# A change to a kernel

A Trainium2 kernel in raw Bass. Each change is traced through the code before it is run; then its result is given, and at the end why.

## The inputs

From the reference program:

~~~python
kernel_name = 'mk_conv_attn_hybrid_d2_conv_nhwc256_r4_683bda'
~~~

The reference program's inputs, by name, type and shape:

~~~text
x: float32 [16, 16, 16, 64]
L0_conv_Wi: float32 [64, 64]
L0_conv_bi: float32 [64]
L0_conv_Wl: float32 [64, 64]
L0_conv_bl: float32 [64]
L0_conv_Wg: float32 [64, 64]
L0_conv_bg: float32 [64]
L0_conv_Wo: float32 [64, 64]
L0_conv_bo: float32 [64]
L0_conv_gamma: float32 [64]
L0_conv_beta: float32 [64]
L1_attn_w_qkv: float32 [64, 192]
L1_attn_b_qkv: float32 [192]
L1_attn_w_proj: float32 [64, 64]
L1_attn_b_proj: float32 [64]
L1_ffn_W_gat: float32 [64, 16]
L1_ffn_att_src: float32 [4, 4]
L1_ffn_att_dst: float32 [4, 4]
L1_ffn_b_gat: float32 [16]
L1_ffn_ln_gamma: float32 [16]
L1_ffn_ln_beta: float32 [16]
L1_ffn_W1: float32 [4, 64, 128]
L1_ffn_b1: float32 [4, 128]
L1_ffn_W2: float32 [4, 128, 64]
L1_ffn_b2: float32 [4, 64]
L1_ffn_edge_index: int32 [2, 262144]
~~~

## The kernel

This version passes the check below. Parts that the changes do not touch are left out, as marked.

~~~python
from contextlib import ExitStack
import numpy as np
import concourse.bass as bass
from concourse import mybir
F32 = mybir.dt.float32
BF16 = mybir.dt.bfloat16
I32 = mybir.dt.int32
U16 = mybir.dt.uint16
ALU = mybir.AluOpType
ACT = mybir.ActivationFunctionType
AX = mybir.AxisListType
P = 128
B, HH, WW, C = 16, 16, 16, 64
U = 2
NP_ = HH * WW // U
T = B * HH * WW
COLS = T // U
CH = 512
NCH = COLS // CH
HEADS, D = 16, 4
G = 4
TERMS = (0, 0, 1, 0, 1, 2)
TERMS_K = (0, 1, 0, 2, 1, 0)
EPS = 1e-5
VW = D + 1
E_N = 262144
EXP = 4
FF = 128
GF = 16
PER = T // P
BUCKET = PER * T
EC = E_N // P
SEG, SEG_R = 128, 3
CAP = 184
SEG2_R = 5
L1N, L3N = EC // SEG * SEG_R * 8, 8 * SEG2_R * 8
USUAL = 160
LT = CAP // 2
NF = GF + 8
HB, LB, HC = 128, 32, 32
DIG = 1.0
NBLK = EC // HC
BIG = 1e30
N_STORE = 4
MCOLS = 4 + GF + 4 + 1
def shape_constants():
    def bf16_bits(x):
        return (np.ascontiguousarray(x, np.float32).view(np.uint32) >> 16).astype(np.uint16)
# ... lines 49 to 54 left out
    upper = np.tile((r + 1) * f(BUCKET), (P, 1)).astype(f)
    lower = np.tile(r * f(BUCKET), (P, 1)).astype(f)
    cols = np.stack([r * BUCKET, r * PER, r % PER], 1).astype(f)
    cf = np.concatenate([ident, pair, mean, ones3, upper, lower, cols, np.tile(np.arange(PER), (P, 1)).astype(f)], 1)
# ... lines 59 to 69 left out
    jpat = bf16_bits(np.tile(np.repeat(DIG + np.arange(HB), HC), (P, 1)))
    return cf, cb, jpat
def build(nc, a, cf, cb, jpat, out):
    ctx = ExitStack()
    with ctx:
        def sb(name, shape, dt=F32):
            return ctx.enter_context(nc.sbuf_tensor(name, shape, dt))
        def sem(name):
            return ctx.enter_context(nc.semaphore(name))
        psum = ctx.enter_context(nc.psum_tensor("psum", [P, 8, CH], F32))
# ... lines 80 to 91 left out
        def part2(off, n, dt=F32):
            t = arena2[:, off:off + n]
            return t if dt == F32 else t.bitcast(dt)
        cB = part2(15488, 5 * P // 2, BF16)
        def select(side, g2):
            return cB[0:96, (2 * side + g2) * P:(2 * side + g2 + 1) * P]
# ... lines 98 to 101 left out
        BI, BG, BL, GA, BE, BO, BP = range(7)
        NBL, EPSC, DIGC, LASTC, UNREAD = 7, 8, 9, 10, 11
# ... lines 104 to 142 left out
        kept = arena3[:, 3, 0:L1N]
        own = arena3[:, 3, 512:512 + CAP]
        slots = arena3[:, 3, 1024:2048].rearrange("p (s b) -> p s b", s=8)
        cand = work[:, 7, 0:1024].rearrange("p (s q) -> p s q", s=8)
        kept2 = work[:, 7, 1024:1024 + L3N]
        upto = work[:, 8, 0:8 * CAP].rearrange("p (n b l) -> p n b l", n=4, b=2)
        excess = work[:, 8, 8 * CAP:8 * CAP + P]
        kept2_last = kept2.rearrange("p (n e) -> p n e", e=40)[:, :, 39]
        hl2 = part2(14880, EC, BF16).rearrange("p (s c) -> p s c", s=2)
        tail = work[:, 9, COLS - 1536:COLS]
        keys = work[:, 6, 0:CAP]
        dl = work[:, 6, CAP:2 * CAP]
        idx = sb("idx", [P, CAP], I32)
        idt = work[:, 5, 0:CAP].bitcast(I32)
        endf = wqkv[:, 0:CAP]
        endt = cF[0:LT, 3 * P + 1:5 * P + 1].rearrange("p (t b) -> p t b", t=2)
        over = sb("over", [P, 9])
        onehot = work[0:LT, 3:7, :].rearrange("p n (b j) -> p (n b) j", j=PER)
        onehott_all = work[:, 1:3, :].rearrange("p n c -> p (n c)")
        onehott = onehott_all[:, 0:PER * CAP // 2].bitcast(BF16).rearrange("p (b l) -> p b l", l=CAP)
        exs = work[0:LT, 0, 1024:2048]
        dlb = work[:, 6, 2 * CAP:2 * CAP + CAP // 2].bitcast(BF16)
        gath = work[:, 7:10, :].rearrange("p n c -> p (n c)")[:, 0:CAP * NF].rearrange("p (l f) -> p l f", f=NF)
        ft = part2(0, 6144)[0:LT, :].rearrange("p (t f b) -> p t f b", t=2, f=NF)
        wm = part2(6144, 6400)[0:LT, :].rearrange("p (t b f) -> p t b f", t=2, f=MCOLS)
# ... lines 168 to 197 left out
        dcp = part2(14080, 3 * 512 // 2, BF16).rearrange("p (t b q f) -> p t b q f", t=3, q=4, f=4)
        r1, r2 = work[:, 9, 320:320 + CAP], work[:, 0, 256:256 + CAP]
        gone = sb("gone", [P, 4])
        fold = part2(12288, LB)
# ... lines 202 to 207 left out
        tab = nc.dram_tensor("node_rows", [T, NF], F32).ap()
        dld = nc.dram_tensor("edge_nodes", [P, CAP], BF16).ap()
        hld = nc.dram_tensor("digits", [P, 2 * EC], BF16).ap()
        featd = nc.dram_tensor("node_columns", [NF, T], F32).ap()
        sumd = nc.dram_tensor("general_sums", [T, 4 + GF], F32).ap()
        GC = 8
# ... lines 214 to 228 left out
        def overflow(eng):
            eng.wait_ge(many_ready, 1)
            return eng.value_load(many[0:1, 0:1], min_val=0, max_val=1)
# ... lines 232 to 248 left out
        weighed = sem("experts_weighed_by_vector")
        gates_turned, gtok_ready, scaled = (sem(n) for n in ("gates_in_token_rows", "token_gates_copied", "experts_scaled_by_scalar"))
        fold_ready, folded = sem("fold_ready"), sem("counts_folded")
        (slots_ready, slots_turned, over_ready, over_max, idx_ready, dl_turned, dl_used, hb_ready, hb_done, h_ready, h_used,
         cnt_done, f1_ready, hid_done, f2_ready, y_done) = (sem(n) for n in (
             "slots_ready", "slots_turned", "over_ready", "over_max", "idx_ready", "dl_turned", "dl_used", "hb_ready",
             "hb_done", "h_ready", "h_used", "cnt_done", "f1_ready", "hid_done", "f2_ready", "y_done"))
        hl_ready, hl_stored, hl_loaded = sem("digits_ready"), sem("digits_stored"), sem("digits_loaded")
        digits_staged = sem("digits_staged")
        lists_copied, bias_chain, bias_ready = sem("list_columns_copied"), sem("bias_chain"), sem("bias_terms_ready")
        (seg_ready, ft_ready, ft_done, ex2_ready, lg_ready, lg_done, w_ready, sums_ready, mg_in, mg_out, gates_done,
         x2t_ready, final_done, oneh) = (sem(n) for n in (
             "seg_ready", "ft_ready", "ft_done", "ex2_ready", "lg_ready", "lg_done", "w_ready", "sums_ready", "merge_in",
             "merge_exp", "gates_done", "x2t_ready", "final_done", "onehot_done"))
        final_chain = sem("final_chain")
        own_sorted, upto_ready, upto_used = (sem(n) for n in ("own_sorted", "upto_ready", "upto_used"))
        ft_first = sem("first_half_copied")
        counts_taken = sem("counts_taken")
        s_rows = sem("rows_loaded")
        digits_split = sem("digits_split")
        pool_steps = sem("pool_steps")
        last_row, edges_scaled, digits_shifted = sem("last_row_number_set"), sem("edge_ends_scaled"), sem("digits_shifted")
        lg_exp = sem("weights_done")
        rest_zeroed, rest_gathered, lists_gathered = (sem(n) for n in ("rest_zeroed", "rest_gathered", "lists_gathered"))
        vstage_zeroed = sem("vstage_zeroed")
        cand_copied = sem("slots_copied")
        tns_ready, exs_done = sem("chunk_staged"), sem("node_scores_copied")
        gathered = (sem("first_half_gathered"), sem("second_half_gathered"))
        pool_went_on = sem("pool_went_on")
        gch = sem("graph_chain")
        wext_done = sem("wext_done")
        rows_listed = sem("list_rows_ready")
        class Steps:
            def __init__(self, eng, sem):
                self.eng, self.sem, self.n, self.base = eng, sem, 0, 0
            def step(self, ins):
                self.n += 1
                ins.then_inc(self.sem, 1)
            def wait(self):
                self.eng.wait_ge(self.sem, self.base + self.n)
            def link(self, ins):
                self.step(ins)
                self.wait()
        dch = sem("dve_chain")
        chain = [0]
        stacked, STACKED = (sem("first_stacked"), sem("stacked")), (16 * 12, 16 * 12 * (NCH - 1))
        staged = sem("batch_staged")
        def batches(eng, body, between=lambda: None):
            for i in range(4):
                body(i, i % 3, True, i > 0, True)
            with eng.Fori(4, B - 3, 3) as i:
                for k in range(3):
                    body(i + k, (1 + k) % 3, True, True, True)
            between()
            for i in range(B - 3, B):
                body(i, i % 3, True, True, i + 1 < B)
            for i in (B, B + 1):
                body(i, i % 3, False, i == B, False)
        EXPANDS = (1, 3, 6, 7)
        def lagged(i, buf, m, lag):
            behind, k = (2, 8 + m - lag) if m < lag else (1, m - lag)
            exists = not isinstance(i, int) or 0 <= i - behind < B
            return (i - behind, (buf - behind) % 3, k) if exists else None
        def slot_pair(i, m):
            n = 8 * (i - 2) + m
            pair = n // 4 * 3 + n % 4
            return pair if 0 <= n < 8 * (B - 5) and n % 4 < 3 and pair < P // 2 else None
        def later(i, first):
            return not isinstance(i, int) or i > first
        def cs(c):
            return slice(c * CH, (c + 1) * CH)
        gt = gtok.rearrange("p b (u e) -> p (b u) e", e=EXP)
        block = ctx.enter_context(nc.Block())
        def by_node(rows, q):
            return rows[1024 * q:1024 * q + 1024, :].rearrange("(p j) f -> j p f", j=PER)
        @block.sync
        def _(sp):
# ... lines 326 to 354 left out
            for k in range(2):
                sp.wait_ge(hb_done, k + 1)
                sp.dma_start(tab.rearrange("(b n u) f -> n b (u f)", n=NP_, u=U)[:, 8 * k:8 * k + 8, :],
                             hbt.rearrange("p b u f -> p b (u f)")[:, 8 * k:8 * k + 8, :]).then_inc(tab_stored, 16)
            sp.wait_ge(tab_stored, 32)
            for q in range(4):
                sp.dma_start(td[32 * q:32 * q + 32, :, :], by_node(tab, q)).then_inc(td_loaded, 16)
            sp.dma_start(srow[:], tab[T - 1:T, :].broadcast_to([P, NF])).then_inc(td_loaded, 16)
            sp.wait_ge(idx_ready, 1)
            sp.dma_start(dld, dlb).then_inc(dl_stored, 16)
            sp.wait_ge(ln_out, 2 * NCH)
            sp.wait_ge(dl_stored, 16)
            for q in range(4):
                sp.dma_start(onehott[32 * q:32 * q + 32, :, :].rearrange("p b l -> p (b l)"),
                             dld[32 * q:32 * q + 32, :].rearrange("(a p) l -> a (p l)", a=1).broadcast_to([PER, PER * CAP])).then_inc(dlb_loaded, 16)
            for k in range(N_STORE):
                sp.wait_ge(final_done, k + 1)
# ... lines 372 to 375 left out
        def _(pool):
            def largest():
                pool.wait_ge(over_ready, 1)
                pool.partition_all_reduce(over[:, 7:9], over[:, 5:7], P, bass.bass_isa.ReduceOp.max).then_inc(over_max, 1)
            gp = Steps(pool, pool_steps)
            pool.dma_start(bqk[:, :], a["L1_attn_b_qkv"][0:2 * C].rearrange("(c k) -> c k", k=1)).then_inc(s_rows, 16)
# ... lines 382 to 391 left out
            def pool_wait(*waits):
                for sem_, value in waits:
                    pool.wait_ge(sem_, value)
                pool.sem_inc(pool_went_on, 1)
            def body(i, buf, one, two, three):
                if not one:
                    return
                if i > 2:
                    pool.wait_ge(pv_done, i * 8 - 16)
                pool.tensor_copy(vstage[:, buf, :, :, 0:VW], v1[:, bass.ds(i * U, U), :, :]).then_inc(staged, 1)
            def keys_upto(pair):
                if pair == 0:
                    pool.wait_ge(own_sorted, 1)
                if pair >= 4:
                    pool.wait_ge(upto_used, pair - 3)
                for n in range(2):
                    gp.step(pool.tensor_scalar(upto[:, pair % 4, n, :], own, upper[:, 2 * pair + n:2 * pair + n + 1], None, ALU.is_le))
                gp.wait()
                pool.tensor_tensor(upto[:, pair % 4, :, :], upto[:, pair % 4, :, :],
                                   own.rearrange("p (n l) -> p n l", n=1).broadcast_to([P, 2, CAP]), ALU.mult).then_inc(upto_ready, 1)
            for i in range(B):
                body(i, i % 3, True, i > 0, True)
                for m in range(8):
                    pair = slot_pair(i, m)
                    if pair is not None:
                        keys_upto(pair)
            rest = gath[:, USUAL:, :]
            pool.wait_ge(staged, B)
            for n in range(2):
                pool.wait_ge(stacked[n], STACKED[n])
            pool.memset(rest, 0.0).then_inc(rest_zeroed, 1)
            pool.wait_ge(rest_zeroed, 1)
            largest()
            def gather(first, last, done):
                for l in range(first, last):
                    pool.indirect_dma_start(gath[:, l, :], None, tab, bass.IndirectOffsetOnAxis(ap=idx[:, l:l + 1], axis=0)).then_inc(done, 16)
            pool.wait_ge(many_ready, 1)
            longer = pool.value_load(many[0:1, 1:2], min_val=0, max_val=1)
            pool.wait_ge(rows_listed, 1)
            pool.wait_ge(tab_stored, 32)
            gather(0, LT, gathered[0])
            gather(LT, USUAL, gathered[1])
            with pool.If(longer > 0):
                gather(USUAL, CAP, rest_gathered)
                pool.wait_ge(rest_gathered, 16 * (CAP - USUAL))
            pool.memset(over[:, 0:1], 0.0).then_inc(lists_gathered, 1)
            pool.wait_ge(s_rows, 16 * 8)
            with pool.If(overflow(pool) > 0):
                pool.wait_ge(gen_start, 1)
                pool.dma_start(edi, a["L1_ffn_edge_index"][1].rearrange("(p c) -> p c", p=P)).then_inc(ge_loaded, 16)
                pool.dma_start(esi, a["L1_ffn_edge_index"][0].rearrange("(p c) -> p c", p=P)).then_inc(ge_loaded, 16)
                pool.wait_ge(gcol_copied, 2)
                pool.dma_start(featd, columns).then_inc(gcol_stored, 16)
                pool.wait_ge(gcol_stored, 16)
                with pool.Fori(0, T // P, 1) as t:
                    pool_wait((gcounted, t + 1))
                    pool.dma_start(grow, tab[bass.ds(t * P, P), :]).then_inc(grow_loaded, 16)
                    for h in range(4):
                        pool_wait((ghead_done, t * 4 + h + 1))
                        pool.dma_start(score, featd[GF + h:GF + h + 1, :].broadcast_to([P, T])).then_inc(gscore_loaded, 16)
                        for e in range(4):
                            pool_wait((gfeat_done, t * GF + 4 * h + e + 1))
                            pool.dma_start(feat, featd[4 * h + e:4 * h + e + 1, :].broadcast_to([P, T])).then_inc(gfeat_loaded, 16)
                    pool_wait((gsum_ready, t + 1))
                    pool.dma_start(sumd[bass.ds(t * P, P), :], gsum).then_inc(gsum_stored, 16)
                    pool_wait((gsum_stored, t * 16 + 16))
                for q in range(4):
                    pool.dma_start(st_den[32 * q:32 * q + 32, :, :], by_node(sumd, q)[:, :, 0:4]).then_inc(gback_loaded, 16)
                    pool.dma_start(st_num[32 * q:32 * q + 32, :, :], by_node(sumd, q)[:, :, 4:4 + GF]).then_inc(gback_loaded, 16)
        @block.tensor
        def _(pe):
# ... lines 463 to 478 left out
            def layernorm(k):
                src = (inp, x1, x1)[k]
                for c in range(NCH):
                    pe.wait_ge(ln_in, k * NCH + c + 1)
                    pe.matmul(ps[:, c, :], mean64, src[:, cs(c)], start=True, stop=True).then_inc(ln_mean, 1)
                for c in range(NCH):
                    pe.wait_ge(ln_sq, k * NCH + c + 1)
                    pe.matmul(ps[:, 4 + c, :], mean64, sq[:, cs(c)], start=True, stop=True).then_inc(ln_var, 1)
# ... lines 487 to 504 left out
            def expand(i, buf, s):
                if s > 0 or later(i, 0):
                    pe.wait_ge(qke_ready, i * 4 + s)
                if s == 2 and later(i, 2):
                    pe.wait_ge(o_done, i - 2)
                if s == 0 and isinstance(i, int) and i < 2:
                    pe.wait_ge(stacked[i], STACKED[i])
                for g2 in range(2):
                    mm = pe.matmul(ps[:, 7, g2 * 256:(g2 + 1) * 256], select(s // 2, g2), stack[:, s, bass.ds(i * 256, 256)],
                                   start=True, stop=True)
                mm.then_inc(ex_ready, 1)
# ... lines 516 to 531 left out
            def scores(i, buf, h):
                if h == 0:
                    pe.wait_ge(qke_ready, i * 4 + 4)
                if 2 <= h < 4 and later(i, 0):
                    pe.wait_ge(q2_ready, i * 2 - 3 + h)
                if h >= 2 or later(i, 0):
# ... lines 538 to 545 left out
            def keep_busy(bank, n):
                for _ in range(n):
                    pe.matmul(ps[:, bank, :], identb, cB[:, 0:CH], start=True, stop=True)
# ... lines 549 to 563 left out
            def turn_maxima(i, more):
                if more and isinstance(i, int):
                    keep_busy(7, 6)
                pe.wait_ge(mz_ready, i + 1)
                pe.wait_ge(mx_done, (i + 1) * 16 + (2 if more else 0))
                for g in range(G):
                    for qt in range(U):
                        mm = pe.matmul(ps[:, g // 2, (g % 2) * 256 + qt * P:(g % 2) * 256 + (qt + 1) * P],
                                       mz[:, qt, g, :, :].rearrange("p j r -> p (j r)"), identb, start=True, stop=True)
                mm.then_inc(mt_ready, 1)
            def turn_outputs(i, more):
                pe.wait_ge(oe_done, i * 2 + 2)
                pe.wait_ge(qke_ready, i * 4 + 14 if more else 4 * B)
                if later(i, 0):
                    pe.wait_ge(o_done, i)
                for qt in range(U):
                    for g in range(G):
                        first = (qt * G + g) * 4 * VW
                        mm = pe.matmul(ps[:, 7, first:first + 4 * VW], ots[:, g, qt * P:(qt + 1) * P], narrow, start=True, stop=True)
                mm.then_inc(ot_ready, 1)
            def turn_finished(first, last):
                for b in range(first, last):
                    mm = pe.transpose(lo[:, b * P:(b + 1) * P], o[:, b, :, :].rearrange("p u c -> p (u c)"), ident)
                    if b % 4 == 3:
                        mm.then_inc(s_ot, 1)
            def body(i, buf, one, two, three):
                for m in range(8):
                    now, before = lagged(i, buf, m, 2), lagged(i, buf, m, 3)
                    if now:
                        scores_t(*now)
                    if two and m == 1:
                        turn_maxima(i - 1, one)
                    if one and m != 1:
                        scores(i, buf, 2 * m)
                        scores(i, buf, 2 * m + 1)
                    if three and m in EXPANDS and m < 5:
                        expand(i + 1, (buf + 1) % 3, EXPANDS.index(m))
                    if before:
                        pv(*before)
                    if one and m == 1:
                        scores(i, buf, 2)
                        scores(i, buf, 3)
                    if m == 4 and later(i, 1):
                        if not one and not two:
                            turn_finished(0, 4)
                        turn_outputs(i - 2, three)
                    if three and m in EXPANDS and m > 5:
                        expand(i + 1, (buf + 1) % 3, EXPANDS.index(m))
            def turn_slots():
                pe.wait_ge(mx_done, 16 * (B - 3))
                pe.wait_ge(slots_ready, 1)
                for n in range(8):
                    mm = pe.transpose(ps[:, n // 4, (n % 4) * P:(n % 4 + 1) * P], slots[:, n, :], ident)
                mm.then_inc(slots_turned, 1)
                pe.wait_ge(qke_ready, 4 * (B - 3) + 4)
                keep_busy(7, 10)
                pe.wait_ge(cand_copied, 1)
# ... lines 621 to 646 left out
            def up(i, e):
                n = 8 * i + 2 * e
                if e == 0:
                    pe.wait_ge(tns_ready, i + 1)
                    if i == 0:
                        pe.wait_ge(hb_done, 2)
                        pe.wait_ge(bias_ready, 3)
                if n >= 4:
                    pe.wait_ge(hid_done, n - 2)
                for u in range(U):
                    pe.matmul(ps[:, 4 * (e % 2) + u, :], w1[C * u:C * u + C, e, :], tns[C * u:C * u + C, :],
                              start=True, stop=True).then_inc(f1_ready, 1)
            def down(i, m):
                e, u, n = m // 2, m % 2, 8 * i + m
                pe.wait_ge(hid_done, n + 1)
                if m >= 2 or later(i, 0):
                    pe.wait_ge(y_done, n - 1)
                pe.matmul(ps[:, 2 + m % 2, 0:4 * C], b2_ones[0:96], b2_terms[0:96, e:e + 1, :].broadcast_to([96, 4, C]), start=True, stop=False)
                for t in range(4):
                    mm = pe.matmul(ps[:, 2 + m % 2, t * C:(t + 1) * C], hid[:, m % 4, t * P:(t + 1) * P], w2[:, e, :],
                                   start=False, stop=(t == 3))
                mm.then_inc(f2_ready, 1)
            def count(blk, buf, first, last):
                if blk % 8 == 0:
                    pe.wait_ge(low_ready, blk // 8 + 1)
                pe.wait_ge(h_ready, blk + 1)
                low_, base = steps_of_low[blk // 8 % 2], blk % 8 * (HC // 2)
                for k in range(0, HC // 2, 2):
                    mm = pe.matmul(ps[:, 7, :], low_[:, base + k:base + k + 2].rearrange("p k m q -> p (k m q)"), oh[:, buf, 0:HB, 2 * k:2 * k + 4],
                                   start=first and k == 0, stop=last and k == HC // 2 - 2)
                mm.then_inc(h_used, 1)
            def chunk(i, first, last):
                up(i, 0)
                for m in range(8):
                    if m % 2 == 0 and m < 6:
                        up(i, m // 2 + 1)
                    down(i, m)
                    count(i * 16 + 2 * m, 0, first and m == 0, False)
                    count(i * 16 + 2 * m + 1, 1, False, last and m == 7)
            for i in range(NCH):
                chunk(i, i == 0, i == NCH - 1)
            ot_all = onehott_all.bitcast(BF16)
            pe.wait_ge(ex2_ready, 1)
            pe.wait_ge(hid_done, 8 * NCH)
            def expand_scores(t):
                for p in range(32):
                    for part in range(3):
                        mm = pe.matmul(ps[:, 5 + t, p * 16:(p + 1) * 16],
                                       ot_all[:, p * CAP + t * LT:p * CAP + t * LT + P],
                                       dcp[:, part, p, :, :].rearrange("p q f -> p (q f)"), start=(part == 0), stop=(part == 2))
                mm.then_inc(lg_ready, 1)
            expand_scores(0)
            pe.wait_ge(fold_ready, 1)
            pe.wait_ge(cnt_done, 1)
            for q in range(4):
                mm = pe.matmul(ps[32 * q:32 * q + 32, 7, 0:32], fold[:], cnt[:, 32 * q:32 * q + 32], start=True, stop=True)
            mm.then_inc(folded, 1)
            expand_scores(1)
            def turn(t):
                pe.wait_ge(gathered[t], 16 * (LT, USUAL - LT)[t])
                if t:
                    pe.wait_ge(lists_gathered, 1)
                for f in range(NF - 4):
                    mm = pe.transpose(ps[0:LT, f // 4, (f % 4) * P:(f % 4 + 1) * P], gath[:, t * LT:(t + 1) * LT, f], ident)
                mm.then_inc(ft_ready, 1)
            def turn_maxima_of_lists(t):
                pe.wait_ge(seg_ready, t + 1)
                for h in range(4):
                    mm = pe.transpose(ps[0:LT, (7, 5)[t], h * P:(h + 1) * P], mseg[t][:, h, :], ident)
                mm.then_inc(ft_ready, 1)
            def sum_lists(t, quarters_):
                for p in range(32):
                    for q in quarters_:
                        mm = pe.matmul(ps[32 * q:32 * q + 32, (6, 2)[t] + p // 16, (p % 16) * MCOLS:(p % 16 + 1) * MCOLS],
                                       onehot[:, t * P + 32 * q + p, :], wm[:, t, 32 * q + p, :], start=True, stop=True)
                return mm
            pe.wait_ge(y_done, 8 * NCH)
            turn(0)
            pe.wait_ge(counts_taken, 1)
            turn_maxima_of_lists(0)
            pe.wait_ge(ft_first, 1)
            turn(1)
            pe.wait_ge(exs_done, 1)
            turn_maxima_of_lists(1)
            pe.wait_ge(w_ready, 1)
            sum_lists(0, (0, 1, 2, 3)).then_inc(sums_ready, 1)
            pe.wait_ge(w_ready, 2)
            sum_lists(1, (0, 1))
            pe.wait_ge(w_ready, 3)
            sum_lists(1, (2, 3)).then_inc(sums_ready, 1)
            def count_pairs(n, first, last):
                pe.wait_ge(goh_ready, n + 1)
                for c in range(GC):
                    for k in range(8):
                        mm = pe.matmul(ps[:, k, :], ohd[:, c, :], ohs[:, c, k * CH:(k + 1) * CH],
                                       start=first and c == 0, stop=last and c == GC - 1)
                mm.then_inc(goh_used, 1)
            with pe.If(overflow(pe) > 0):
# ... lines 745 to 770 left out
        def _(act):
# ... lines 772 to 806 left out
            def layernorm(k):
                act.activation(bcol[:, UNREAD:UNREAD + 1], bcol[:, EPSC:EPSC + 1], ACT.Ln)
                for c in range(NCH):
                    act.wait_ge(ln_cent, k * NCH + c + 1)
                    act.activation(sq[:, cs(c)], xc[:, cs(c)], ACT.Square).then_inc(ln_sq, 1)
                for c in range(NCH):
                    act.wait_ge(ln_var, k * NCH + c + 1)
                    act.activation(xn[:, cs(c)], ps[:, 4 + c, :], ACT.Ln, bias=bcol[:, EPSC:EPSC + 1]).then_inc(ln_log, 1)
                for c in range(NCH):
                    act.wait_ge(ln_log, k * NCH + c + 1)
                    act.activation(xn[:, cs(c)], xn[:, cs(c)], ACT.Exp, scale=-0.5).then_inc(ln_sd, 1)
# ... lines 818 to 824 left out
            def take(i, buf, s):
                act.wait_ge(ex_ready, i * 4 + s + 1)
                dst = qke[:, buf, s // 2, 2 * (s % 2):2 * (s % 2) + 2, :].rearrange("p g q -> p (g q)")
                if s < 2:
                    act.copy(dst, ps[:, 7, :]).then_inc(qke_ready, 1)
                else:
                    act.activation(dst, ps[:, 7, :], ACT.Identity, bias=ones3).then_inc(qke_ready, 1)
            def body(i, buf, one, two, three):
                for m in range(8):
                    now = lagged(i, buf, m, 2)
                    if now:
# ... lines 836 to 840 left out
                        if n == 4:
# ... lines 842 to 844 left out
                            act.copy(ots[:, 0:2, :].rearrange("p g q -> p (g q)"), ps[:, 6, :]).then_inc(oe_done, 1)
                    if m == 2 and later(i, 1):
                        act.wait_ge(pv_done, (i - 1) * 8)
                        act.copy(ots[:, 2:4, :].rearrange("p g q -> p (g q)"), ps[:, 6, :]).then_inc(oe_done, 1)
                    if three and m in EXPANDS:
                        take(i + 1, (buf + 1) % 3, EXPANDS.index(m))
            for s in range(4):
# ... lines 852 to 860 left out
            def low_steps(half, first):
                if half >= 2 and first == 0:
                    act.wait_ge(h_used, 8 * (half - 1))
                src = hl2[:, 1, 256 * half:256 * half + 256].rearrange("p (k q) -> p k q", q=2)
                for m in range(first, first + 8):
                    ins = act.activation(steps_of_low[half % 2][:, :, m, :], src, ACT.Sign, scale=-1.0, bias=thresholds[:, m:m + 1])
                if first == LB - 8:
                    ins.then_inc(low_ready, 1)
# ... lines 869 to 872 left out
            def hidden(i, m):
                n = 8 * i + m
                if m == 0:
                    if later(i, 0):
                        act.wait_ge(f1_ready, n)
                    act.copy(tns, tn[:, bass.ds(i * CH, CH)]).then_inc(tns_ready, 1)
                act.wait_ge(f1_ready, n + 1)
                if m >= 4 or later(i, 0):
                    act.wait_ge(f2_ready, n - 3)
                act.activation(hid[:, m % 4, :], ps[:, 4 * (m // 2 % 2) + m % 2, :], ACT.Gelu, bias=b1c[:, m // 2:m // 2 + 1]).then_inc(hid_done, 1)
            ybv = yb.rearrange("p (b u) e c -> p b u e c", u=U)
            def expert_out(i, m):
                act.wait_ge(f2_ready, 8 * i + m + 1)
                act.copy(ybv[:, bass.ds(i * 4, 4), m % 2, m // 2, :], ps[:, 2 + m % 2, 0:4 * C].rearrange("p (t c) -> p t c", c=C)).then_inc(y_done, 1)
            def experts(i):
                for m in range(8):
                    hidden(i, m)
                    if m:
                        expert_out(i, m - 1)
                    if 2 * i + m // 4 < 7:
                        low_steps(2 * i + m // 4 + 1, m % 4 * 8)
                expert_out(i, 7)
# ... lines 895 to 900 left out
            def exps(n):
                for k in range(2):
                    act.wait_ge(mg_in, n * 2 + k + 1)
                    act.activation(dtmp[k], dtmp[k], ACT.Exp).then_inc(mg_out, 1)
# ... lines 905 to 908 left out
            def weights(n, t, bs):
                act.wait_ge(lg_done, n)
                act.activation(wm[:, t, bs, 0:4].rearrange("p b h -> p h b"), elog[:, t, :, bs], ACT.Exp).then_inc(lg_exp, 1)
# ... lines 912 to 936 left out
        def _(v):
            def link(ins):
                chain[0] += 1
                ins.then_inc(dch, 1)
                v.wait_ge(dch, chain[0])
# ... lines 942 to 951 left out
            gf = "p b (h e) -> p b h e"
            def rounds(first, last, n, outs, ins_):
                for r in range(first, last):
                    for o_, i_ in zip(outs, ins_):
                        g.step(v.max(o_[:, 8 * r:8 * r + 8], i_))
                    g.wait()
                    if r < n - 1:
                        for o_, i_ in zip(outs, ins_):
                            g.step(v.match_replace(i_, o_[:, 8 * r:8 * r + 8], i_, 0.0))
                        g.wait()
            def sort_runs(first, last):
                rounds(0, SEG_R, SEG_R, [kept[:, 24 * n:24 * n + 24] for n in range(first, last)],
                       [key0[:, SEG * n:SEG * n + SEG] for n in range(first, last)])
            def sort_own(first, last):
                rounds(first, last, CAP // 8, [own], [kept])
            v.wait_ge(s_xt, 1)
# ... lines 968 to 999 left out
            def scans(lam, x, fwd, rev):
                link(v.tensor_copy(laf[:], lam[:]))
                chain[0] += 2
                v.memset(laf[:].rearrange("p (n a) -> p n a", a=16)[:, :, 0:1], 0.0).then_inc(dch, 1)
                v.memset(lam[:].rearrange("p (n a) -> p n a", a=16)[:, :, 15:16], 0.0).then_inc(dch, 1)
                v.wait_ge(dch, chain[0])
                chain[0] += 1
                v.tensor_tensor_scan(fwd[:], laf[:], x[:], 0.0, ALU.mult, ALU.add).then_inc(dch, 1)
                link(v.tensor_tensor_scan(rev[:, ::-1], lam[:, ::-1], x[:, ::-1], 0.0, ALU.mult, ALU.add))
                link(v.tensor_tensor(fwd[:], fwd[:], rev[:], ALU.add))
# ... lines 1010 to 1019 left out
            v.wait_ge(ln_in, NCH)
            def layernorm(k, out, last, aside=lambda: None):
                src = (inp, x1, x1)[k]
                for c in range(NCH):
                    v.wait_ge(ln_mean, k * NCH + c + 1)
                    v.tensor_tensor(xc[:, cs(c)], src[:, cs(c)], ps[:, c, :], ALU.subtract).then_inc(ln_cent, 1)
                aside()
                for c in range(NCH):
                    v.wait_ge(ln_sd, k * NCH + c + 1)
                    last(c, v.tensor_tensor(out[:, cs(c)], xc[:, cs(c)], xn[:, cs(c)], ALU.mult))
            def gated(c, ins):
                link(ins)
                link(v.tensor_scalar(xc[:, cs(c)], xc[:, cs(c)], bcol[:, GA:GA + 1], bcol[:, BE:BE + 1], ALU.mult, ALU.add))
                v.tensor_tensor(xc[:, cs(c)], xc[:, cs(c)], gate[:, cs(c)], ALU.mult).then_inc(s_feat, 1)
            def second_runs():
                sort_runs(4, 8)
                v.wait_ge(digits_shifted, 2)
                v.scalar_tensor_tensor(hl[:, 0, :], ktmp, 512.0, high.bitcast(F32), ALU.mult, ALU.max).then_inc(hl_ready, 1)
# ... lines 1038 to 1044 left out
            def last_runs():
                sort_runs(12, 16)
                g.link(v.reduce_max(over[:, 0:1], kept.rearrange("p (n e) -> p n e", e=24)[:, :, 23], AX.X))
# ... lines 1048 to 1071 left out
            def bucket_slots(pair):
                v.wait_ge(upto_ready, pair + 1)
                g.step(v.max(slots[:, :, 2 * pair], upto[:, pair % 4, 0, :]))
                v.max(slots[:, :, 2 * pair + 1], upto[:, pair % 4, 1, :]).then_inc(upto_used, 1)
            def slots_end():
                g.link(v.tensor_copy(over[:, 1:2], own[:, CAP - 1:CAP]))
                v.wait_ge(upto_used, P // 2)
                g.link(v.tensor_tensor(excess, slots[:, 7, :], lower, ALU.is_gt))
                g.link(v.tensor_tensor(excess, excess, slots[:, 7, :], ALU.mult))
                v.reduce_max(over[:, 2:3], excess, AX.X).then_inc(slots_ready, 1)
            def take_slots():
                cf_ = cand.rearrange("p s q -> p (s q)")
                v.wait_ge(slots_turned, 1)
                v.tensor_copy(cf_, lo[:, 0:1024]).then_inc(cand_copied, 1)
                v.wait_ge(cand_copied, 1)
                g.link(v.scalar_tensor_tensor(cf_, cf_, my_lower, cf_, ALU.is_gt, ALU.mult))
            def sort_sixteens(pair, r):
                two = range(2 * pair, 2 * pair + 2)
                rounds(r, r + 1, SEG2_R, [kept2[:, 40 * n:40 * n + 40] for n in two], [cand[:, :, 16 * n:16 * n + 16] for n in two])
            def sort_bucket(first, last):
                rounds(first, last, CAP // 8, [keys], [kept2])
            def fold_scores():
                v.wait_ge(fw_loaded, 16 * 9)
                v.wait_ge(s_rows, 16 * 8)
                for n in range(2):
                    g.link(v.tensor_tensor(attt[:, n, :], wext[:, 0:GF], attb[:, n, :], ALU.mult))
                    g.step(v.reduce_sum(wext[:, GF + 4 * n:GF + 4 * n + 4], attt[:, n, :].rearrange("p (h e) -> p h e", h=4), AX.X))
                g.link(v.memset(wpair, 0.0))
                for u in range(U):
                    v.tensor_copy(wpair[C * u:C * u + C, u * NF:(u + 1) * NF], wext[C * u:C * u + C, :]).then_inc(wext_done, 1)
# ... lines 1102 to 1125 left out
            def finish_lists():
                g.step(v.reduce_max(over[:, 3:4], kept2_last, AX.X))
                g.link(v.tensor_copy(over[:, 4:5], keys[:, CAP - 1:CAP]))
                v.wait_ge(slots_ready, 1)
                g.link(v.reduce_max(over[:, 5:6], over[:, 0:5], AX.X))
                v.tensor_copy(over[:, 6:7], keys[:, USUAL:USUAL + 1]).then_inc(over_ready, 1)
                v.wait_ge(over_max, 1)
                v.tensor_scalar(many[:], over[:, 7:9], 1.0, None, ALU.min).then_inc(many_ready, 1)
                g.link(v.scalar_tensor_tensor(keys[:], keys[:], over[:, 7:8], keys[:], ALU.is_gt, ALU.mult))
                g.link(v.tensor_copy(idt, keys[:]))
                v.tensor_scalar(idx[:], idt, T - 1, T - 1, ALU.bitwise_xor, ALU.bitwise_and).then_inc(rows_listed, 1)
                v.wait_ge(rows_listed, 1)
                g.link(v.tensor_single_scalar(idt, idt, 12, ALU.logical_shift_right))
# ... lines 1139 to 1141 left out
                g.step(v.tensor_copy(dlb, dl))
                g.link(v.tensor_tensor(endf[:, 0:CAP - 1], dl[:, 0:CAP - 1], dl[:, 1:CAP], ALU.not_equal))
                g.step(v.memset(endf[:, LT - 1:LT], 1.0))
                v.memset(endf[:, CAP - 1:CAP], 1.0).then_inc(idx_ready, 1)
                v.wait_ge(idx_ready, 1)
                g.wait()
            def list_one_hots(k):
                if k == 0:
                    v.wait_ge(dl_stored, 16)
                r = slice(64 * k, 64 * k + 64)
                v.tensor_tensor(onehot[:, r, :], dlt[:, r].rearrange("p (b j) -> p b j", j=1).broadcast_to([LT, 64, PER]),
                                jrow[0:LT, :].rearrange("p (b j) -> p b j", b=1).broadcast_to([LT, 64, PER]), ALU.is_equal).then_inc(oneh, 1)
            def list_one_hots_by_bucket():
                v.wait_ge(dlb_loaded, 64)
                v.tensor_scalar(onehott, onehott, my_j, None, ALU.is_equal).then_inc(oneh, 1)
# ... lines 1157 to 1174 left out
            def body(i, buf, one, two, three):
                if one:
                    for h in range(HEADS):
                        v.wait_ge(s1_ready, i * 16 + h + 1)
                        v.reduce_max(mx[:, h, :], ps[:, h % 2, :].rearrange("p (u k) -> p u k", u=U), AX.X).then_inc(mx_done, 1)
                        if h % 2 and h < HEADS - 1:
                            aside(i, h // 2)
                        if h == 1 and two:
                            subtract_maxima(i - 1, (buf - 1) % 3)
                        if h == 11 and later(i, 1):
                            normalise(i - 2)
                    v.wait_ge(mx_done, i * 16 + 16)
                    v.tensor_scalar(mr[:, 0], mx[:], -1.0, None, ALU.mult).then_inc(mxc, 1)
                    def part(t, qt):
                        return mz[:, qt, :, :, 24 + t]
                    def val(k, qt):
                        return mr[:, k, :, qt].rearrange("p (g j) -> p g j", j=4)
# ... lines 1192 to 1207 left out
            def subtract_maxima(i, buf):
                v.wait_ge(mt_ready, i + 1)
                for b in range(2):
                    v.tensor_tensor(q2[:, 2 * b:2 * b + 2, :].rearrange("p g q -> p (g q)"), ps[:, b, :],
                                    qke[:, buf, 0, 2 * b:2 * b + 2, :].rearrange("p g q -> p (g q)"), ALU.add).then_inc(q2_ready, 1)
            def normalise(j_):
                v.wait_ge(ot_ready, j_ + 1)
                pvv = [ps[:, 7, qt * HEADS * VW:(qt + 1) * HEADS * VW].rearrange("p (h r) -> p h r", r=VW) for qt in range(U)]
                for qt in range(U):
                    v.reciprocal(rden[:, qt, :], pvv[qt][:, :, D]).then_inc(rd_done, 1)
                for qt in range(U):
                    v.wait_ge(rd_done, j_ * 3 + 2 + qt)
                    ins = v.tensor_tensor(o[:, bass.ds(j_, 1), qt, :].rearrange("p a (h d) -> p (a h) d", d=D), pvv[qt][:, :, 0:D],
                                          rden[:, qt, :].rearrange("p (h k) -> p h k", k=1).broadcast_to([P, HEADS, D]), ALU.mult)
                    ins.then_inc((rd_done, o_done)[qt], 1)
# ... lines 1223 to 1239 left out
            layernorm(2, tn, lambda c, ins: ins.then_inc(ln_out, 1), lambda: sort_bucket(18, 22))
            sort_bucket(22, CAP // 8)
            finish_lists()
            def one_hot_block(blk, buf):
                if later(blk, 1):
                    v.wait_ge(h_used, blk - 1)
                if blk % 16 == 0:
                    if blk:
                        v.wait_ge(h_ready, blk)
                    v.tensor_copy(pdig_w, hl2_w[:, 0, blk * HC // 2:blk * HC // 2 + CH // 2]).then_inc(digits_staged, 1)
                    v.wait_ge(digits_staged, blk // 16 + 1)
                here = slice(blk % 16 * HC, blk % 16 * HC + HC)
                v.tensor_tensor(oh[:, buf, 0:HB, :], jp, pdig[:, here].rearrange("p (j c) -> p j c", j=1).broadcast_to([P, HB, HC]),
                                ALU.is_equal).then_inc(h_ready, 1)
            d4 = td[:, :, GF + 4:NF]
            quarters = [(slice(32 * q, 32 * q + 32), q) for q in range(4)]
            def split_scores():
                v.wait_ge(td_loaded, 80)
                g.link(v.memset(dcp, 0.0))
                for r_, q in quarters:
                    g.step(v.tensor_copy(dcp[r_, 0, :, q, :], d4[r_]))
                g.wait()
                for r_, q in quarters:
                    g.step(v.tensor_tensor(dcr[r_], d4[r_], dcp[r_, 0, :, q, :], ALU.subtract))
                g.wait()
                for r_, q in quarters:
                    g.step(v.tensor_copy(dcp[r_, 1, :, q, :], dcr[r_]))
                g.wait()
                for r_, q in quarters:
                    g.step(v.tensor_tensor(dcp[r_, 2, :, q, :], dcr[r_], dcp[r_, 1, :, q, :], ALU.subtract))
                g.link(v.memset(onehott_all[:, PER * CAP // 2:PER * CAP // 2 + P], 0.0))
                v.memset(gone[:, 0:1], 0.0).then_inc(ex2_ready, 1)
            def segment_bounds():
                g.step(v.tensor_scalar(r2, endf[:], -BIG, None, ALU.mult))
                g.step(v.tensor_scalar(r1[:, 1:CAP], endf[:, 0:CAP - 1], -BIG, None, ALU.mult))
                g.link(v.memset(r1[:, 0:1], -BIG))
            def list_maxima(t):
                v.wait_ge(gathered[t], 16 * (LT, USUAL - LT)[t])
                if t:
                    v.wait_ge(lists_gathered, 1)
                part = slice(t * LT, (t + 1) * LT)
                for h in range(4):
                    g.step(v.tensor_tensor_scan(fscan[t][:, h, :], r1[:, part], gath[:, part, GF + h], 0.0, ALU.add, ALU.max))
                g.wait()
                for h in range(4):
                    ins = v.tensor_tensor_scan(mseg[t][:, h, ::-1], r2[:, part][:, ::-1], fscan[t][:, h, ::-1], 0.0, ALU.add, ALU.max)
                    if h < 3:
                        g.step(ins)
                ins.then_inc(seg_ready, 1)
            def chunk(i):
                for m in range(16):
                    if m == 14 and i == 3:
                        list_maxima(0)
                    if m == 6 and i < 2:
                        list_one_hots(i)
                    if m == 12 and i == 1:
                        list_one_hots_by_bucket()
                    if m == 12 and i == 2:
                        split_scores()
                    if m == 12 and i == 3:
                        segment_bounds()
                    one_hot_block(i * 16 + m, m % 2)
            g.step(v.reduce_sum(halves, ident.rearrange("p (h m q) -> p h m q", h=2, m=LB), AX.X))
            g.link(v.reduce_sum(own_column.rearrange("p (h q) -> p h q", h=2), ident.rearrange("p (h m q) -> p h q m", h=2, m=LB), AX.X))
            g.link(v.tensor_tensor(halves[:, 0], halves[:, 0], halves[:, 1], ALU.add))
# ... lines 1305 to 1318 left out
            def leaky(dst, src):
                g.link(v.scalar_tensor_tensor(dst, src, 0.2, src, ALU.mult, ALU.max))
            heads4 = lambda t: t.rearrange("p b (h k) -> p b h k", k=1).broadcast_to([P, PER, 4, 4])
            def old_maxima():
                g.link(v.tensor_tensor(dtmp[3], st_m[:], d4, ALU.add))
                leaky(dtmp[4], dtmp[3])
            def rescale(m_new):
                g.link(v.tensor_tensor(dtmp[3], m_new, d4, ALU.add))
                leaky(dtmp[5], dtmp[3])
                v.tensor_tensor(dtmp[0], dtmp[4], dtmp[5], ALU.subtract).then_inc(mg_in, 1)
# ... lines 1329 to 1360 left out
            def logits(t, qs):
                bs = slice(32 * qs.start, 32 * qs.stop)
                g.step(v.tensor_tensor(by_q(elog[:, t])[:, :, qs], by_q(ft[:, t, GF:GF + 4, :])[:, :, qs], exv[:, t, :, qs], ALU.add))
                g.step(v.tensor_tensor(by_q(emax[:, t])[:, :, qs], by_q(ft[:, t, GF + 4:NF, :])[:, :, qs], exv[:, t, :, qs], ALU.add))
                g.wait()
                el, em = elog[:, t, :, bs], emax[:, t, :, bs]
                g.step(v.scalar_tensor_tensor(el, el, 0.2, el, ALU.mult, ALU.max))
                g.step(v.scalar_tensor_tensor(em, em, 0.2, em, ALU.mult, ALU.max))
                g.wait()
                v.tensor_tensor(el, el, em, ALU.subtract).then_inc(lg_done, 1)
            def weigh_lists(n, t, bs):
                size = bs.stop - bs.start
                g.step(v.tensor_tensor(wm[:, t, bs, 4 + GF:8 + GF].rearrange("p b h -> p h b"), ft[:, t, GF + 4:NF, bs],
                                       endt[:, t, bs].rearrange("p (h b) -> p h b", h=1).broadcast_to([LT, 4, size]), ALU.mult))
                v.wait_ge(lg_exp, n)
                for h in range(4):
                    g.step(v.tensor_tensor(wm[:, t, bs, 4 + 4 * h:8 + 4 * h], ft[:, t, 4 * h:4 * h + 4, bs].rearrange("p e b -> p b e"),
                                           wm[:, t, bs, h:h + 1].broadcast_to([LT, size, 4]), ALU.mult))
                g.wait()
                v.memset(gone[:, n:n + 1], 0.0).then_inc(w_ready, 1)
# ... lines 1381 to 1421 left out
            with v.If(overflow(v) > 0):
# ... lines 1423 to 1439 left out
                GSTEPS = 45
# ... lines 1441 to 1531 left out
            def weigh(k):
                r = slice(8 * k, 8 * k + 8)
                v.tensor_tensor(yb[:, r, 0:2, :], yb[:, r, 0:2, :],
                                gt[:, r, 0:2].rearrange("p t (e c) -> p t e c", c=1).broadcast_to([P, 8, 2, C]), ALU.mult).then_inc(weighed, 1)
            def combine(k):
                r = slice(8 * k, 8 * k + 8)
                v.wait_ge(weighed, k + 1)
                v.wait_ge(scaled, k + 1)
                v.tensor_tensor(yb[:, r, 0:2, :], yb[:, r, 0:2, :], yb[:, r, 2:4, :], ALU.add).then_inc(final_chain, 1)
                v.wait_ge(final_chain, 2 * k + 1)
                v.tensor_tensor(yb[:, r, 0, :], yb[:, r, 0, :], yb[:, r, 1, :], ALU.add).then_inc(final_chain, 1)
                v.wait_ge(final_chain, 2 * k + 2)
                v.tensor_tensor(fin[:, r, :], yb[:, r, 0, :], ps[:, k, :].rearrange("p (t c) -> p t c", c=C), ALU.add).then_inc(final_done, 1)
# ... lines 1545 to 1549 left out
def kernel(**inputs):
# ... lines 1551 to 1555 left out
    for name, value in given.items():
        value = np.ascontiguousarray(value)
        arrays[f"in_{name}_dram"] = value
        args[name] = nc.dram_tensor(f"in_{name}_dram", list(value.shape), mybir.dt.from_np(value.dtype), kind="ExternalInput").ap()
    out = nc.dram_tensor("out_dram", [B, HH, WW, C], F32, kind="ExternalOutput").ap()
# ... lines 1561 to 1564 left out
~~~

## The check

Each version is built for the chip and then run in the instruction-level simulator with its race detector on. The run must end, and the outputs must be finite and agree with the reference within bounds. A version can fail by a data race, a semaphore race, a deadlock, NaN or inf, wrong values, a read of memory that it has not written, or a refusal by the build. The simulator fills memory that was never written with NaN and refuses most reads of bytes that still belong to an earlier tile.

## Change 1, to the kernel above

~~~diff
--- before.py
+++ after.py
@@ -424,6 +424,8 @@
             largest()
             def gather(first, last, done):
                 for l in range(first, last):
+                    if l < USUAL and l - first >= 4:
+                        pool.wait_ge(done, 16 * (l - first - 3))
                     pool.indirect_dma_start(gath[:, l, :], None, tab, bass.IndirectOffsetOnAxis(ap=idx[:, l:l + 1], axis=0)).then_inc(done, 16)
             pool.wait_ge(many_ready, 1)
             longer = pool.value_load(many[0:1, 1:2], min_val=0, max_val=1)
~~~

### Trace

1. The diff has one hunk, inside `gather(first, last, done)` on the Pool queue. Before the indirect DMA of column `l` it adds `pool.wait_ge(done, 16 * (l - first - 3))`, when `l < USUAL` and `l - first >= 4`. It touches the semaphores `gathered[0]` and `gathered[1]`. By the guard it does not touch `rest_gathered`. No buffer, shape, operand or increment changes.

2. The constants are CAP = 184, LT = 92 and USUAL = 160. The calls are `gather(0, LT, gathered[0])` with 92 DMAs, `gather(LT, USUAL, gathered[1])` with 68, and `gather(USUAL, CAP, rest_gathered)` under `pool.If(longer > 0)`. In the third call `l` starts at 160, so `l < USUAL` is false and no wait is added.

3. Can an added wait never be met? First call:
   - l = 0..3 have no wait.
   - l = 4 waits for 16 with four DMAs issued (64 promised).
   - l = 46 waits for 688 with 46 issued (736 promised).
   - l = 91 waits for 1408 with 91 issued (1456 promised).

   In the second call, l = 96 waits for 16 with four issued, and l = 159 waits for 16·64 = 1024 with 67 issued (1072 promised). Each target lies 48 below what has already been issued. The DMAs depend on `rows_listed` and `tab_stored`, both awaited before the first `gather`, and not on any later Pool instruction. No cycle arises.

4. Do the final consumers still see the right totals? `turn(t)` and `list_maxima(t)` wait for `16 * (LT, USUAL - LT)[t]`, which is 1472 and 1088. The increments stay 92·16 and 68·16. Both consumers wait for the whole sum, which only the completion of every DMA can give. Those waits are unaffected.

5. Which increments can meet an added wait? At l = 4, columns 0, 1, 2 and 3 are all in flight on `gathered[0]`. Each is issued as `indirect_dma_start(...).then_inc(done, 16)`, with nothing between them. The wait is `done >= 16`. The Trainium skill's DMA page states that a DMA's count of 16 is made of separate +1 writes from SDMA engines that finish independently. It adds that where two DMAs in flight share one semaphore, a wait for the first's count can pass on the second's early increments. So 16 may come from column 0 alone, or from a mixture of columns 0 to 3.

6. Does the queue order close that? All the gathers leave from one Pool queue. The same page says that nothing orders DMAs across the 16 engines, and that sharing a queue is not a substitute for the completion semaphore. Issue order therefore does not make column 0's sixteen increments the first sixteen.

7. Does a later trip repair it? At l = 5 the wait is 32. The l = 4 wait proved only that some 16 of the promised 64 arrived, so columns 0 to 4 may all still be partly outstanding. With 80 promised, 32 is again an intermediate value. At l = 91 the wait is 1408 of 1456 promised, and the missing 48 may be spread over more than three columns. Every added wait, 88 in the first call and 64 in the second, is of this kind.

8. How do the printed waits on DMA counts compare? `tab_stored` 32 follows two stores, `td_loaded` 80 follows five loads, `dlb_loaded` 64 follows four, and `rest_gathered` waits for 16·24 after 24. Each takes the full sum of what was issued. `gathered` is split into two semaphores, one per half, so a consumer of the first half never uses a partial count. The added waits are the only ones in these lines that stop short of the issued total.

9. Does a partial wait damage data? Column `l` writes `gath[:, l, :]`, disjoint from other columns. It reads `idx`, ordered by `rows_listed`, and `tab`, ordered by `tab_stored`. No access relies on the throttle, so neither a data race nor wrong values follow. `rest` was zeroed under `rest_zeroed` and covers only columns from 160 on. The operands of the DMA are unchanged and stay legal.

10. Weighing: deadlock, values and memory close. What remains is the ambiguous wait of steps 5 to 7, present from l = 4 of the first call on every schedule. The only doubt is whether the detector credits same-queue DMAs with ordered completion, which the Trainium skill denies. The forecast is a semaphore race at the first added wait, `done >= 16` with four gathers in flight.

Verdict before the run: it fails with a semaphore race (chance of passing: 27 in 100).

### Result

The version failed with a semaphore race.

~~~text
SemaphoreRace: Pool (I-557) waits for semaphore $242 first_half_gathered >= 16, which can be met by Pool (I-545) (incremented it to 16) and also by Pool (I-554) (incremented it to 64): on hardware the wait may pass after either.
~~~

## Trying a fix

Step 5 found it: `first_half_gathered >= 16` is the first added wait, and the increments to 16 and to 64 belong to the first and fourth gathers. A repair must wait for everything issued; pausing after each four keeps the limit of four and one semaphore per consumer.

~~~diff
--- before.py
+++ after.py
@@ -425,6 +425,6 @@
             def gather(first, last, done):
                 for l in range(first, last):
-                    if l < USUAL and l - first >= 4:
-                        pool.wait_ge(done, 16 * (l - first - 3))
+                    if l < USUAL and l > first and (l - first) % 4 == 0:
+                        pool.wait_ge(done, 16 * (l - first))
                     pool.indirect_dma_start(gath[:, l, :], None, tab, bass.IndirectOffsetOnAxis(ap=idx[:, l:l + 1], axis=0)).then_inc(done, 16)
             pool.wait_ge(many_ready, 1)
~~~

Before the fifth gather the wait is 64 with 64 promised, and every later wait, up to 1408 at `l = 88` and 1024 at `l = 156`, equals the issued total. Later increments are ordered after the wait, so none can stand in. No target exceeds its promise, and the consumers' 1472 and 1088 remain. The remaining risk is a fault elsewhere that the stopped run never reached; no printed line suggests one. Chance of passing: 93 in 100.

The patched version passed the check.

The run confirms that the drained waits pass; the patched version was not run on a chip. The patch cures the fault: each wait takes all that had been issued on its semaphore before it. Waiting for everything issued is not the only repair, as the try has it: four semaphores, used in turn with one gather in flight on each, would keep the sliding window, with the consumers waiting on all four. The semaphores kept are one per half, not one per consumer: `turn(t)` and `list_maxima(t)` both wait on `gathered[t]`. It gives up the sliding window, since four gathers must all land before the next starts. The limit of four holds only within each of the first two calls: columns 92 to 95 can start beside 88 to 91, and the third call has no added wait. The printed lines show no other place to mend.

## Why change 1 failed

A wait for part of what is promised on a semaphore names no particular DMA unless the other increments are ordered after it or after the counted ones; the Trainium skill's DMA page gives the ground, engines finishing independently. Before the change the printed waits on the two `gathered` semaphores took only full sums. By the code a chip's data would be unharmed, since columns are disjoint and consumers still wait for full sums (not run on a chip).

The trace in hindsight. The forecast was right, by the true cause. Step 5 decided it, and the counts of steps 3 and 7 that bear on it hold. Step 10's open doubt, whether the detector credits gathers of one queue with ordered completion, is settled for this wait: it does not. Step 9's finding of no data damage rests on printed lines. The failing run stopped at the race and did not test it, and the patched version's pass tests it only with the stricter waits.

To carry over. When a throttle is added to a stream of DMAs sharing one semaphore, compare each wait with the total already issued on it; a smaller value can be met by a mixture of completions, even from one queue, unless the increments that the wait does not count are ordered after the wait or after the counted ones.
